# A change to a kernel

A Trainium2 kernel in raw Bass. Each change is traced through the code before it is run; then its result is given, and at the end why.

## The inputs

From the reference program:

~~~python
kernel_name = 'mk_prb_d2_jaxref_r8_f9c1cd'
~~~

The reference program's inputs, by name, type and shape:

~~~text
L0_attn_x: float32 [32, 256, 128]
L0_attn_Wq: float32 [128, 128]
L0_attn_bq: float32 [128]
L0_attn_Wdown: float32 [128, 32]
L0_attn_bdown: float32 [32]
L0_attn_Wup: float32 [32, 256]
L0_attn_bup: float32 [256]
L0_attn_Wout: float32 [128, 128]
L0_attn_bout: float32 [128]
L0_ffn_W_gate: float32 [128, 8]
L0_ffn_W_in: float32 [8, 128, 512]
L0_ffn_b_in: float32 [8, 512]
L0_ffn_W_out: float32 [8, 512, 128]
L0_ffn_b_out: float32 [8, 128]
L1_attn_W_in: float32 [128, 384]
L1_attn_b_in: float32 [384]
L1_attn_k0: float32 [1, 128, 128]
L1_attn_k1: float32 [1, 128, 128]
L1_attn_gamma: float32 [128]
L1_attn_beta: float32 [128]
L1_attn_W_out: float32 [128, 128]
L1_attn_b_out: float32 [128]
L1_ffn_gate_w: float32 [8, 128]
L1_ffn_w1: float32 [8, 128, 512]
L1_ffn_b1: float32 [8, 512]
L1_ffn_w2: float32 [8, 512, 128]
L1_ffn_b2: float32 [8, 128]
~~~

## The kernel

This version passes the check below. Parts that the changes do not touch are left out, as marked.

~~~python
import concourse.bass as bass
from concourse import mybir
from contextlib import ExitStack
P = 128
BATCH, TIME, D = 32, 256, 128
BLKS = TIME // P
NT = BATCH * BLKS
H, DH = 16, 8
LAT = 32
E, HID = 8, 512
MK = HID // P
FT = 256
FR = FT // P
NF = 2 * NT * P // FT + E - 1
NFL = NF
DR = D + 2
FILL = 8
NFILL = -(-NF * FT // (FILL * P))
TOKS = NT * P
TAPS = 128
SCALE = float(DH) ** -0.5
EPS = 1e-5
BIG = 3.0e38
C_ID, C_TRI, C_R8, C_THR, C_IOTA = 0, P, 2 * P, 2 * P + E, 2 * P + E + NT * P // FT
C_END = C_IOTA + NFL + 2
NTHR = NT * P // FT
W_Q, W_G0, W_O0, W_IN1, W_G1, W_O1, W_GAM, W_BET, W_END = 0, 128, 136, 264, 648, 656, 784, 785, 786
R_END = 1024
B_QKV, B_O0, B_IN1, B_O1, B_END = 0, 3 * D, 4 * D, 7 * D, 8 * D
WCAT = HID + MK * D + MK
NPAIR = NT // 2
NG = NT // 4
OWN = 11
H_DVE = 4
T_FIRST = 10
QKV_APART = T_FIRST + 2
HEADS_APART = T_FIRST - 3
def tiles_of(b):
    f0, f1 = (7 * (b - T_FIRST + i) // 2 for i in range(2))
    return [f for f in range(max(f0, 0), min(f1, NF))]
def qkv_at(b):
    return () if b < T_FIRST else (1, 2) if b == T_FIRST else (0, 1)
FIRST = tuple((j, j + 16) for j in range(0, NT, 16))
ROWS_PARTS = 4
TAGS_EARLY = 48
ADD_POOL = 6
COUNTS_AT = 7
LAST_STEP = max(NPAIR + 3, T_FIRST + 2 * NF // 7)
def mixed_layers(nc, x, consts, w128, w32, rows, moe0, bout0, moe1, bout1, kpad0, kpad1, out):
    fp32, bf16, i32, u32 = mybir.dt.float32, mybir.dt.bfloat16, mybir.dt.int32, mybir.dt.uint32
    ALU, ACT, AX = mybir.AluOpType, mybir.ActivationFunctionType, mybir.AxisListType
    ds = bass.ds
    ctx = ExitStack()
    with ctx:
        def sb(name, shape, dt=fp32):
            return ctx.enter_context(nc.sbuf_tensor(name, shape, dt))
        def sem(name):
            return ctx.enter_context(nc.semaphore(name))
        def dram(name, shape, dt=fp32):
            return nc.dram_tensor(name, shape, dt, kind="Internal").ap()
        sorted_x = [dram(f"sorted_x{n}", (NFILL * FILL * P, DR)) for n in range(2)]
        y_d = [dram(f"y_tok{n}", (2 * TOKS + FILL * P, D)) for n in range(2)]
        xt_d = dram("xt_d", (NG, P, 4 * P))
        bo3_d = [dram(f"bo3_{n}", (3, E * D), bf16) for n in range(2)]
        b3_d = dram("b3_d", (3, B_END), bf16)
        res_d = dram("res_d", (P, NT * D))
        X = sb("X", [P, NT, D])
        XN = sb("XN", [P, NT, DR])
        BG = sb("BG", [P, 16384])
        FF = sb("FF", [P, 8736])
        TPB = sb("TPB", [P, 3072 + FILL * DR])
# ... lines 72 to 89 left out
        tmp = sb("tmp", [P, 2, NT])
        wt = sb("wt", [P, 2, NT])
        small = sb("small", [P, 6, E])
        best = sb("best", [P, 6, NT])
        idx = sb("idx", [P, 2, NT], u32)
        eid = sb("eid", [P, NFL], i32)
# ... lines 96 to 99 left out
        rank8 = cst[:, C_R8:C_R8 + E]
# ... lines 101 to 105 left out
        S = BG[:, 13312:14336].rearrange("p (s n) -> p s n", s=2)
# ... lines 107 to 109 left out
        O = BG[:, 14432:14688]
        On = BG[:, 14688:15456].rearrange("p (s n) -> p s n", s=3)
        OT = BG[:, 15456:15712]
# ... lines 113 to 123 left out
        V = BG[:, 0:8192]
        X1 = BG[:, 8192:16384]
        R = X1.rearrange("p (j d) -> p j d", d=D)
# ... lines 127 to 136 left out
        HT = FF[:, 0:8192].rearrange("p (g n) -> p g n", g=NG)
# ... lines 138 to 140 left out
        rts = [[a[:, i * 512:(i + 1) * 512].rearrange("p (j e) -> p j e", e=E) for i in range(7)] for a in (FF, TPB)]
# ... lines 142 to 144 left out
        ps = [ctx.enter_context(nc.psum_tensor(f"ps{i}", [P, 512], fp32)) for i in range(8)]
        psH = ps[0:4]
        psT, psY, psQ, psA = ps[4:8]
# ... lines 148 to 178 left out
        s_xt = sem("xT_ready")
        s_gate = sem("gate_logits")
        s_xtst = [sem(f"xT_stored{i}") for i in range(8)]
        s_ex = sem("gate_exp")
        s_rin = sem("route_exp_in")
        s_tot = sem("route_totals")
        s_rank = sem("route_counts_in")
# ... lines 186 to 200 left out
        s_qkv = sem("qkv_ready")
        s_pp = sem("pool_product_halves")
        s_own = sem("vector_products_ready")
        s_S = sem("scores_psum")
        s_sub = sem("scores_ready")
        s_exp = sem("probs_ready")
        s_pv = sem("values_weighted")
        s_on = sem("heads_ready")
        s_ot = sem("heads_transposed")
        s_otsb = sem("headsT_ready")
        s_ao = sem("attention_out_psum")
        s_xup = sem("attention_added")
        s_comb = sem("combined")
        s_resst = sem("x1_stored")
        s_resld = sem("x1_loaded")
        s_hg = sem("gate_rows_of_scalar")
        s_hd = sem("gate_rows_of_vector")
        s_xnr = sem("layer1_rows_ready")
        s_rev = sem("reversed_times_ready")
        s_pps = sem("projection_psum")
        s_pev = sem("projection_ready")
        s_gps = sem("second_gate_psum")
        s_gev = sem("second_gate_ready")
        s_tp = [sem(f"toeplitz_loaded{i}") for i in range(3)]
        s_cmm = sem("conv_psum")
        s_cev = sem("conv_ready")
        s_cg = sem("conv_gathered")
        s_ctr = sem("conv_transposed")
        s_cT = sem("convT_ready")
        s_ops = sem("conv_out_psum")
        s_oev = sem("conv_out_added")
        s_out = sem("out_stored")
        block = ctx.enter_context(nc.Block())
        x_v = x.rearrange("b (k p) d -> p k b d", p=P)
        out_v = out.rearrange("b (k p) d -> p k b d", p=P)
        sx_v = [t[0:NF * FT, :].rearrange("(f p r) d -> f p (r d)", p=P, r=FR) for t in sorted_x]
        fill_v = [t.rearrange("(c p r) d -> c p (r d)", p=P, r=FILL) for t in sorted_x]
        y_v = [t[0:2 * TOKS, :].rearrange("(p n) d -> p (n d)", p=P) for t in y_d]
        moe, bout_d, kpad = [moe0, moe1], [bout0, bout1], [kpad0, kpad1]
        YW = 8 * 2 * D
        def by_dve(g):
            return g % 4 == 3 or g % 4 == 1 and g < NG // 2
        def gate_rows(g):
            return (xg, xT)[g % 2][:, (g // 2) % 2, :]
        def outputs(layer, i):
            return Y0f[:, i, :, :] if layer == 0 and i < 4 else Y0[:, i % 4, :, :]
        def qkv_bank(m, t):
            return (psT, psY)[t] if m < QKV_APART else psQ
        def hidden_bank(G, half):
            return psH[(2 * G + half) % 3]
        def heads_bank(b):
            return psQ if b < HEADS_APART else psH[3]
        def wait(eng, s, n):
            if n > 0:
                eng.wait_ge(s, n)
        def qk_product(eng, b, t, h0=0, n=H):
            q = qkv[:, b % 4, t, h0 * DH:(h0 + n) * DH].rearrange("p (h e) -> p h e", h=n)
            k = qkv[:, b % 4, t, D:2 * D].rearrange("p (g e) -> p g e", g=H)
            o = t * 2048 + h0 * D
            return eng.tensor_tensor(
                prod[:, b % 2, o:o + n * D].rearrange("p (h g e) -> p h g e", h=n, g=H),
                q[:, :, None, :].to_broadcast([P, n, H, DH]), k[:, None, :, :].to_broadcast([P, n, H, DH]), ALU.mult)
        @block.sync
        def _(sp):
# ... lines 265 to 268 left out
            def fill(layer, c):
                sp.dma_start(fill_v[layer][c, :, :], pat).then_inc(s_zf[layer], 16)
            def load_xp(m):
                wait(sp, s_qps, 2 * (m - 4) + 2)
                sp.dma_start(xp[:, m % 4, :], xt_pairs[m // 2, m % 2, :, :]).then_inc(s_xp[m % 4], 16)
# ... lines 274 to 287 left out
            def load_rows(layer, f):
                G = layer * NF + f
                sp.dma_start(xs[:, G % 4, :, :].rearrange("p r n -> p (r n)"), sx_v[layer][f, :, :])\
                    .then_inc(s_xs[G % 4], 16)
            def load_weights(layer, f):
                G = layer * NF + f
                e = sp.value_load(eid[0:1, f:f + 1], min_val=0, max_val=E - 1)
                sp.dma_start(wc[:, G % 4, :], moe[layer][ds(e, 1), :, :].rearrange("a p n -> p (a n)"))\
                    .then_inc(s_w[G % 4], 16)
                sp.dma_start(bo[0:3, G % 4, :], bo3_d[layer][:, ds(e * D, D)]).then_inc(s_w[G % 4], 16)
            def first_tiles(layer):
                sp.wait_ge(s_route, layer + 1)
                for f in range(4):
                    load_weights(layer, f)
                sp.wait_ge(s_sc[0], 16 * 2 * TAGS_EARLY * (layer + 1))
                sp.wait_ge(s_sc[1], 16 * 2 * (NT - TAGS_EARLY) * (layer + 1))
                for f in range(4):
                    load_rows(layer, f)
            def tile_ahead(layer, f):
                sp.wait_ge(s_yev, layer * NF + f - 3)
                load_rows(layer, f)
                load_weights(layer, f)
            def store_out(i):
                sp.wait_ge(s_oev, 2 * i + 2)
                sp.wait_ge(s_comb, 8 + i + 1)
                k, b0 = i // 4, (i % 4) * 8
                sp.dma_start(out_v[:, k, b0:b0 + 8, :], R[:, 8 * i:8 * i + 8, :]).then_inc(s_out, 16)
            def load_outputs(layer):
# ... lines 316 to 318 left out
                for i in range(8):
                    if layer == 0 and i == 4:
                        sp.wait_ge(s_sub, NPAIR)
                    if layer == 1 and i == 0:
                        sp.wait_ge(s_cg, NG)
                    wait(sp, s_comb, 8 + i - 3 if layer == 1 and i >= 4 else 0)
                    sp.dma_start(outputs(layer, i).rearrange("p c n -> p (c n)"),
                                 y_v[layer][:, i * YW:(i + 1) * YW]).then_inc(s_yl[i], 16)
# ... lines 327 to 344 left out
            def conv_matrices(cv):
                for n in range(D // 8):
                    N = 16 * cv + n
                    wait(sp, s_cmm, N - 2)
                    if N == 2:
                        sp.wait_ge(s_gps, NG)
                    src = bass.AP(kpad[cv].tensor, n * (8 * 3 * TAPS) + cv, [[1, P], [3 * TAPS, 8], [1, 2 * P]])
                    sp.dma_start(tp[N % 3], src).then_inc(s_tp[N % 3], 16)
# ... lines 353 to 372 left out
        def _(pool):
            psteps = [0]
            def plink(ins):
                psteps[0] += 1
                ins.then_inc(s_pst, 1)
                pool.wait_ge(s_pst, psteps[0])
# ... lines 379 to 382 left out
            def split(dst, src, left):
                plink(pool.tensor_copy(dst[:, 0, :], src))
                plink(pool.tensor_tensor(left, src, dst[:, 0, :], ALU.subtract))
                plink(pool.tensor_copy(dst[:, 1, :], left))
                plink(pool.tensor_tensor(left, left, dst[:, 1, :], ALU.subtract))
                plink(pool.tensor_copy(dst[:, 2, :], left))
            pool.wait_ge(s_bf, 48)
# ... lines 390 to 400 left out
            pool.wait_ge(s_b3st, 64)
            for c0, c1 in ((0, B_IN1), (B_O1, B_END)):
                pool.dma_start(b3[0:3, c0:c1], b3_d[:, c0:c1]).then_inc(s_b3, 16)
            pool.wait_ge(s_inf, 1)
            split(in3, inf, inr)
            pool.dma_start(b3_d[:, B_IN1:B_O1].rearrange("(a i) n -> a i n", a=1), in3).then_inc(s_b3xst, 16)
            pool.wait_ge(s_b3xst, 16)
            pool.dma_start(b3[0:3, B_IN1:B_O1], b3_d[:, B_IN1:B_O1]).then_inc(s_b3x, 16)
            def beside_tensor_engine(layer, n):
                if layer == 0:
                    if n >= 14 and n % 6 == 2:
                        b, half = divmod((n - 14) // 6, 2)
                        if half:
                            wait(pool, s_pv, b)
                        else:
                            pool.wait_ge(s_own, b + 2)
                elif n < 34:
                    if n >= 6 and n % 4 == 2:
                        pool.wait_ge(s_pps, min(14 + n // 2, NT // 2))
                elif n >= 40 and n % 6 == 4:
                    pool.wait_ge(s_cmm, min((n - 40) // 3 + 1, 2 * D // 8))
            def scatter(layer):
                pool.wait_ge(s_zf[layer], 16 * NFILL)
                if layer == 1:
                    pool.wait_ge(s_xnr, ROWS_PARTS)
                for k in range(2):
                    pool.wait_ge(s_rows, 2 * layer + k + 1)
                    for part, (j0, j1) in enumerate(((0, TAGS_EARLY), (TAGS_EARLY, NT))):
                        wait(pool, s_sc[part], 16 * (j1 - j0) * (2 * layer + k))
                        pool.tensor_copy(XN[:, j0:j1, D + 1], wt[:, k, j0:j1])
                        plink(pool.tensor_copy(XN[:, j0:j1, D].bitcast(u32), tags[:, k, j0:j1]))
                        for j in range(j0, j1):
                            beside_tensor_engine(layer, k * NT + j)
                            pool.indirect_dma_start(
                                sorted_x[layer], bass.IndirectOffsetOnAxis(ap=idx[:, k, j:j + 1], axis=0),
                                XN[:, j, :], None).then_inc(s_sc[part], 16)
            def scatter_outputs(layer, f):
                G = layer * NF + f
                pool.wait_ge(s_yev, G + 1)
                for r in range(FR):
                    pool.indirect_dma_start(
                        y_d[layer], bass.IndirectOffsetOnAxis(ap=yidx[:, G % 4, r:r + 1], axis=0),
                        ys[:, G % 4, r * D:(r + 1) * D], None).then_inc(s_ysc[G % 4], 16)
            scatter(0)
            for b in range(OWN - 1, LAST_STEP + 1):
                late = [f - 3 for f in tiles_of(b) if f >= 3]
                if b + 1 < NPAIR:
                    pool.wait_ge(s_qkv, 2 * (b + 1) + 2)
                    pool.wait_ge(s_sub, b + 1)
                    qk_product(pool, b + 1, 0).then_inc(s_pp, 1)
# ... lines 451 to 461 left out
            for q in range(3):
                pool.wait_ge(s_shift, q + 1)
                for j in range(16 * q, 16 * q + 16):
                    t = pool.tensor_scalar(XN[:, j, 0:D], X[:, j, :], rstd[:, 0, j:j + 1], shift[:, 0, j:j + 1],
                                           ALU.mult, ALU.add)
                t.then_inc(s_xnr, 1)
            scatter(1)
            for f in range(NF):
                scatter_outputs(1, f)
        @block.scalar
        def _(act):
# ... lines 473 to 479 left out
            def copy_xT(layer, g):
                G = layer * NG + g
                act.wait_ge(s_tr, G + 1)
                if layer == 0:
                    wait(act, s_gate, G - 7)
                    wait(act, s_xtst[g % 8], 16 * (g // 8))
                    act.copy(xT0[:, g % 8, :], psH[g % 2][:, :]).then_inc(s_xt, 1)
                else:
                    act.copy(HT[:, g, :], psH[g % 4][:, :]).then_inc(s_xt, 1)
            def std_dev(n, j0, j1, norms):
                act.wait_ge(s_var, n)
                act.activation(sdev[:, 0:norms, j0:j1], var[:, 0:norms, j0:j1], ACT.Sqrt).then_inc(s_rstd, 1)
            def rows_T(layer, f):
                G = layer * NF + f
                act.wait_ge(s_XT, G + 1)
                wait(act, s_H, 2 * (G - 2) + 2)
                act.copy(xsT[:, G % 2, :], psT[:, 0:FT]).then_inc(s_xsT, 1)
            def gelus(layer, f):
                G = layer * NF + f
                wait(act, s_Y, G - 1)
                for m in range(MK):
                    if m % 2 == 0:
                        act.wait_ge(s_H, 2 * G + 1 + m // 2)
                    g = act.activation(hT[:, G % 2, m, :], hidden_bank(G, m // 2)[:, (m % 2) * FT:(m % 2 + 1) * FT],
                                       ACT.Gelu, bias=wc[:, G % 4, HID + MK * D + m:HID + MK * D + m + 1])
                g.then_inc(s_gelu, 1)
            def expert_evac(layer, f):
                G = layer * NF + f
                act.wait_ge(s_Y, G + 1)
                wait(act, s_ysc[G % 4], 32 * (G // 4))
                act.copy(yidx[:, G % 4, :], xs[:, G % 4, :, D].bitcast(u32))
                for r in range(FR):
                    t = act.activation(ys[:, G % 4, r * D:(r + 1) * D], psY[:, r * D:(r + 1) * D], ACT.Copy,
                                       scale=xs[:, G % 4, r, D + 1:D + 2])
                t.then_inc(s_yev, 1)
# ... lines 515 to 528 left out
            def pair_heads(b):
                act.wait_ge(s_ot, b + 1)
                wait(act, s_ao, b)
                act.copy(OT, heads_bank(b)[:, 0:256]).then_inc(s_otsb, 1)
            def pair_exp(b):
                act.wait_ge(s_sub, b + 1)
                wait(act, s_pv, b)
                act.activation(psP[:, :], S[:, b % 2, :], ACT.Exp, scale=SCALE).then_inc(s_exp, 1)
            std_dev(1, *FIRST[0], 1)
            std_dev(2, *FIRST[1], 1)
# ... lines 539 to 549 left out
            for m in range(2):
                for t in range(2):
                    evac_qkv(m, t)
            act.wait_ge(s_rin, 1)
            act.activation(best[:, 4, :], best[:, 4, :], ACT.Exp).then_inc(s_ex, 1)
            for b in range(LAST_STEP + 1):
                tiles = tiles_of(b)
                if b == T_FIRST:
                    rows_T(0, 0)
                    rows_T(0, 1)
                for c in range(max(len(tiles), 3)):
                    if c < len(tiles):
                        gelus(0, tiles[c])
                    if b + 2 < NPAIR and c in qkv_at(b):
                        evac_qkv(b + 2, qkv_at(b).index(c))
                    if c == (1 if b < T_FIRST else 2) and b < NPAIR:
                        pair_exp(b)
                    if c < len(tiles) and tiles[c] > 0:
                        expert_evac(0, tiles[c] - 1)
                    if c < len(tiles) and tiles[c] + 2 < NF:
                        rows_T(0, tiles[c] + 2)
                    if c < len(tiles) and tiles[c] == NF - 1:
                        expert_evac(0, NF - 1)
                    if b + 2 < NPAIR and b < T_FIRST and c == 2:
                        for t in range(2):
                            evac_qkv(b + 2, t)
                    if c == max(len(tiles), 3) - 1 and 3 <= b < NPAIR + 3:
                        pair_heads(b - 3)
            def norm_rows(dst, j, n):
                return act.activation(dst, X[:, j, :], ACT.Identity, scale=rstd[:, n, j:j + 1], bias=shift[:, n, j:j + 1])
            std_dev(5, 0, 16, 2)
            for q in range(4):
                act.wait_ge(s_shift, q + 1)
                for g in range(4 * q, 4 * q + 4):
                    if not by_dve(g):
                        wait(act, s_tr, NG + g - 3 if g >= 4 else 0)
                        for k in range(4):
                            t = norm_rows(gate_rows(g)[:, k * D:(k + 1) * D], 4 * g + k, 1)
                        t.then_inc(s_hg, 1)
                for g in range(4 * q, 4 * q + 3):
                    copy_xT(1, g)
                if q < 3:
                    std_dev(6 + q, 16 * q + 16, 16 * q + 32, 2)
                copy_xT(1, 4 * q + 3)
            def reverse(g):
                act.copy(xT[:, g % 2, :].rearrange("p (k n) -> p k n", k=4),
                         HT[:, g, :].rearrange("p (k n) -> p k n", k=4)[:, :, ::-1]).then_inc(s_rev, 1)
            act.wait_ge(s_xt, 2 * NG)
            reverse(0)
            reverse(1)
            act.wait_ge(s_rin, 2)
            lg = rts[1][6].rearrange("p j e -> p (j e)")
            act.activation(lg, lg, ACT.Exp).then_inc(s_ex, 1)
            act.wait_ge(s_comb, 8)
            for u in range(NT // 2):
                act.wait_ge(s_pps, u + 1)
                act.copy(VX1j[:, 2 * u:2 * u + 2, :], psV[u % 4][:, :].rearrange("p (j n) -> p j n", j=2))\
                    .then_inc(s_pev, 1)
                if u % 2 == 1 and u // 2 + 2 < NG:
                    reverse(u // 2 + 2)
            rows_T(1, 0)
            rows_T(1, 1)
            for f in range(NF):
                gelus(1, f)
                if f > 0:
                    expert_evac(1, f - 1)
                if f + 2 < NF:
                    rows_T(1, f + 2)
            expert_evac(1, NF - 1)
            def out_T(g):
                act.wait_ge(s_ctr, g + 1)
                wait(act, s_ops, g - 1)
                act.copy(xT[:, g % 2, :], psH[g % 2][:, :]).then_inc(s_cT, 1)
            for g in range(NG):
                out_T(g)
        @block.tensor
        def _(pe):
# ... lines 627 to 629 left out
            def key_value(row):
                kv = row.rearrange("p (g e) -> p g e", g=H)
                return ((0, kv[:, :, 0:DH]), (D, kv[:, :, DH:2 * DH].rearrange("p g e -> p e g")))
            for c0, w in key_value(w3s[:, P:P + 2 * D]):
                t = pe.matmul(psT[:, c0:c0 + D], w3s[:, 0:P], w, start=True, stop=True)
# ... lines 635 to 639 left out
            t.then_inc(s_bps, 1)
            pe.matmul(psA[0:1, 0:3 * D], w1s[:, W_BET:W_BET + 1], w1s[:, W_IN1:W_IN1 + 3 * D], start=True, stop=False)
            pe.matmul(psA[0:1, 0:3 * D], ones[0:1, 0:1], rws[:, B_IN1:B_IN1 + 3 * D], start=False, stop=True)\
                .then_inc(s_inps, 1)
            def transposes_and_gates(layer, wg):
# ... lines 645 to 649 left out
                def gates(g):
                    pe.wait_ge(s_xt, NG * layer + g + 1)
                    if layer == 0 and g == 12:
                        pe.wait_ge(s_inf, 1)
                    for k in range(4):
                        j = 4 * g + k
                        bank, c0 = (psQ, j * E) if j < 48 else (psA, (j - 48) * E)
                        n = min(P, 512 - c0)
                        src = xT0[:, g % 8, :] if layer == 0 else HT[:, g, :]
                        t = pe.matmul(bank[:, c0:c0 + n], src[:, k * P:(k + 1) * P],
                                      w1s[:, wg:wg + n], start=True, stop=True)
                    t.then_inc(s_gate, 1)
                for g in range(NG):
                    if layer == 0:
# ... lines 664 to 666 left out
                    else:
                        bank = psH[g % 4]
                        made = len([n for n in range(g + 1) if by_dve(n) == by_dve(g)])
                        pe.wait_ge(s_hd if by_dve(g) else s_hg, made)
                        wait(pe, s_xt, NG + g - 3 if g >= 4 else 0)
                    for k in range(4):
                        src = XN[:, 4 * g + k, 0:D] if layer == 0 else gate_rows(g)[:, k * D:(k + 1) * D]
# ... lines 674 to 678 left out
            def route_counts(layer):
                pe.wait_ge(s_rank, layer + 1)
                pe.matmul(psA[:, 0:E], tri, small[:, 0, :], start=True, stop=True)
                pe.matmul(psA[:, E:2 * E], ones[:, :], small[:, 0, :], start=True, stop=True).then_inc(s_tot, 1)
            def rows_X(layer, f):
                G = layer * NF + f
                pe.wait_ge(s_xs[G % 4], 16 * (G // 4 + 1))
                wait(pe, s_xsT, G)
                for r in range(FR):
                    t = pe.transpose(psT[:, r * P:(r + 1) * P], xs[:, G % 4, r, 0:D], ident)
                t.then_inc(s_XT, 1)
            def hidden(layer, f):
                G = layer * NF + f
# ... lines 692 to 703 left out
            def expert_out(layer, f):
                G = layer * NF + f
                pe.wait_ge(s_gelu, G + 1)
                wait(pe, s_yev, G)
                pe.matmul(psY[:, 0:FT].rearrange("p (r d) -> p r d", r=FR), ones3[:, :],
                          bo[:, G % 4, None, :].to_broadcast([P, FR, D]), start=True, stop=False)
                for r in range(FR):
                    for m in range(MK):
                        t = pe.matmul(psY[:, r * P:(r + 1) * P], hT[:, G % 2, m, r * P:(r + 1) * P],
                                      wc[:, G % 4, HID + m * D:HID + (m + 1) * D],
                                      start=False, stop=(r == FR - 1 and m == MK - 1))
                t.then_inc(s_Y, 1)
            def heads_T(b):
                pe.wait_ge(s_on, b + 1)
                wait(pe, s_xup, b)
                if b == HEADS_APART:
                    pe.wait_ge(s_sub, OWN - 1)
                for t in range(2):
                    i = pe.transpose(heads_bank(b)[:, t * P:(t + 1) * P], On[:, b % 3, t * P:(t + 1) * P], ident)
                i.then_inc(s_ot, 1)
            def heads_out(b):
                pe.wait_ge(s_otsb, b + 1)
                pe.matmul(heads_bank(b)[:, 0:256].rearrange("p (t d) -> p t d", t=2), ones3[:, :],
                          b3[:, None, B_O0:B_O0 + D].to_broadcast([P, 2, D]), start=True, stop=False)
                for t in range(2):
                    i = pe.matmul(heads_bank(b)[:, t * P:(t + 1) * P], OT[:, t * P:(t + 1) * P],
                                  w1s[:, W_O0:W_O0 + D], start=False, stop=(t == 1))
                i.then_inc(s_ao, 1)
            def sum_products(b):
                pe.wait_ge(s_own, b + 1)
                wait(pe, s_sub, b - 1)
                pr = prod[:, b % 2, :].rearrange("p (t e n) -> p e t n", t=2, e=DH)
                for e in range(DH):
                    t = pe.matmul(psS[b % 2][:, :].rearrange("p (t n) -> p t n", t=2), ident, pr[:, e, :, :],
                                  start=(e == 0), stop=(e == DH - 1))
                t.then_inc(s_S, 1)
# ... lines 740 to 800 left out
            def project_gate2(g):
                wait(pe, s_gev, g - 1)
                bank = psH[2 + g % 2]
                pe.matmul(bank[:, :].rearrange("p (k d) -> p k d", k=4), ones3[:, :],
                          b3[:, None, B_IN1 + 2 * D:B_IN1 + 3 * D].to_broadcast([P, 4, D]), start=True, stop=False)
                for k in range(4):
                    t = pe.matmul(bank[:, k * P:(k + 1) * P], HT[:, g, k * P:(k + 1) * P],
                                  w1s[:, W_IN1 + 2 * D:W_IN1 + 3 * D], start=False, stop=(k == 3))
                t.then_inc(s_gps, 1)
# ... lines 810 to 820 left out
            def convolution(cv):
                diag = P if cv == 0 else 0
                for n in range(D // 8):
                    N = 16 * cv + n
# ... lines 825 to 847 left out
            def out_tiles_T(g):
                pe.wait_ge(s_cg, g + 1)
                wait(pe, s_cT, g - 1)
                for k in range(4):
                    t = pe.transpose(psH[g % 2][:, k * P:(k + 1) * P], X[:, 4 * g + k, :], ident)
                t.then_inc(s_ctr, 1)
            def out_project(g):
                pe.wait_ge(s_cT, g + 1)
                wait(pe, s_oev, g - 3)
                bank = psO[g % 4]
                pe.matmul(bank[:, :].rearrange("p (k d) -> p k d", k=4), ones3[:, :],
                          b3[:, None, B_O1:B_O1 + D].to_broadcast([P, 4, D]), start=True, stop=False)
                for k in range(4):
                    t = pe.matmul(bank[:, k * P:(k + 1) * P], xT[:, g % 2, k * P:(k + 1) * P],
                                  w1s[:, W_O1:W_O1 + D], start=False, stop=(k == 3))
                t.then_inc(s_ops, 1)
# ... lines 864 to 869 left out
        def _(dve):
            steps = [0]
            def mark(ins):
                steps[0] += 1
                ins.then_inc(s_v, 1)
                return steps[0]
            def link(ins):
                dve.wait_ge(s_v, mark(ins))
            def stats_of(src, j0, j1, loads=False):
                for j in range(j0, j1):
                    if loads and j % 16 == 0:
                        dve.wait_ge(s_x[j // 16], 16)
                    t = dve.bn_stats(stats[:, j, :], src[:, j, :])
                link(t)
            def variance(j0, j1, norms):
                me, qe, mo, qo = (stats[:, j0:j1, i] for i in (1, 2, 4, 5))
                mn, rv, tm = mean[:, j0:j1], rawv[:, j0:j1], tmp[:, 0, j0:j1]
                dve.tensor_tensor(mn, me, mo, ALU.add)
                dve.tensor_tensor(rv, qe, qo, ALU.add)
                link(dve.tensor_tensor(tm, me, mo, ALU.subtract))
                link(dve.scalar_tensor_tensor(out=tm, in0=tm, scalar=0.25, in1=tm, op0=ALU.mult, op1=ALU.mult))
                link(dve.scalar_tensor_tensor(out=rv, in0=rv, scalar=1.0 / D, in1=tm, op0=ALU.mult, op1=ALU.add))
                t = dve.tensor_scalar(var[:, 0, j0:j1], rv, 1.0, EPS, ALU.mult, ALU.add)
                if norms == 2:
                    t = dve.tensor_scalar(var[:, 1, j0:j1], rv, 1.0 + EPS, EPS * EPS, ALU.mult, ALU.add)
                t.then_inc(s_var, 1)
            def inverse_root(n, j0, j1, norms):
                r, v, t, sd = (a[:, 0:norms, j0:j1] for a in (rstd, var, tmp, sdev))
                dve.wait_ge(s_var, n)
                dve.wait_ge(s_rstd, n)
                link(dve.reciprocal(r, sd))
                link(dve.tensor_tensor(t, r, r, ALU.mult))
                link(dve.scalar_tensor_tensor(out=t, in0=t, scalar=-0.5, in1=v, op0=ALU.mult, op1=ALU.mult))
                link(dve.scalar_tensor_tensor(out=r, in0=t, scalar=1.5, in1=r, op0=ALU.add, op1=ALU.mult))
                return dve.scalar_tensor_tensor(
                    out=shift[:, 0:norms, j0:j1], in0=mean[:, None, j0:j1].to_broadcast([P, norms, j1 - j0]), scalar=-0.5,
                    in1=r, op0=ALU.mult, op1=ALU.mult)
            def norm_rows(j):
                return dve.tensor_scalar(XN[:, j, 0:D], X[:, j, :], rstd[:, 0, j:j + 1], shift[:, 0, j:j + 1],
                                         ALU.mult, ALU.add)
            def normalise(j0, j1):
                for j in range(j0, j1):
                    t = norm_rows(j)
                    if j % 4 == 3:
                        t.then_inc(s_xn, 1)
            m1, m2, k1, k2, ta, tb = (best[:, i, :] for i in range(6))
            base, tot, nt, end, off = (small[:, i, :] for i in range(1, 6))
            def bt(ap, n):
                return ap[:, :, None].to_broadcast([P, NT, n])
            def be(ap):
                return ap[:, None, :].to_broadcast([P, NT, E])
            def route_scores(layer):
                dve.wait_ge(s_gate, NG * (layer + 1))
                first = psQ[:, 0:48 * E].rearrange("p (j e) -> p j e", e=E)
                rest = psA[:, 0:16 * E].rearrange("p (j e) -> p j e", e=E)
                if layer == 0:
                    rt_L = rts[0][0]
                    dve.tensor_copy(rt_L[:, 0:48, :], first)
                    link(dve.tensor_copy(rt_L[:, 48:NT, :], rest))
                else:
                    rt_X, ratio = rts[1][6], best[:, 5, :]
                    dve.tensor_tensor(rt_X[:, 0:48, :], first, ratio[:, 0:48, None].to_broadcast([P, 48, E]), ALU.mult)
                    link(dve.tensor_tensor(rt_X[:, 48:NT, :], rest, ratio[:, 48:NT, None].to_broadcast([P, 16, E]),
                                           ALU.mult))
                    link(dve.tensor_reduce(m1, rt_X, AX.X, ALU.max))
                    link(dve.tensor_tensor(rt_X, rt_X, bt(m1, E), ALU.subtract))
                    dve.sem_inc(s_rin, 1)
            def route_softmax():
                rt_L, rt_X = rts[1][0], rts[1][6]
                dve.wait_ge(s_ex, 2)
                link(dve.tensor_reduce(m1, rt_X, AX.X, ALU.add))
                link(dve.reciprocal(m2, m1))
                link(dve.tensor_tensor(rt_L, rt_X, bt(m2, E), ALU.mult))
            def route_best(layer, n):
                rt_L, oh1, oh2, t0 = rts[layer][0:4]
                m, k, oh = ((m1, k1, oh1), (m2, k2, oh2))[n]
                link(dve.tensor_reduce(m, rt_L, AX.X, ALU.max))
                link(dve.tensor_tensor(t0, rt_L, bt(m, E), ALU.is_equal))
                link(dve.tensor_tensor(t0, t0, be(rank8), ALU.mult))
                link(dve.tensor_reduce(k, t0, AX.X, ALU.max))
                link(dve.tensor_tensor(oh, be(rank8), bt(k, E), ALU.is_equal))
                if n == 0:
                    link(dve.scalar_tensor_tensor(out=rt_L, in0=oh, scalar=-BIG, in1=rt_L, op0=ALU.mult, op1=ALU.add))
            def route_weights(layer):
                if layer == 0:
                    dve.wait_ge(s_ex, 1)
                    link(dve.tensor_scalar(tb, ta, 1.0, None, ALU.add))
                    link(dve.reciprocal(wt[:, 0, :], tb))
                    link(dve.tensor_tensor(wt[:, 1, :], ta, wt[:, 0, :], ALU.mult))
                else:
                    link(dve.tensor_tensor(ta, m1, m2, ALU.add))
                    link(dve.tensor_scalar(ta, ta, 1e-9, None, ALU.add))
                    link(dve.reciprocal(tb, ta))
                    dve.tensor_tensor(wt[:, 0, :], m1, tb, ALU.mult)
                    link(dve.tensor_tensor(wt[:, 1, :], m2, tb, ALU.mult))
            def route_ranks(layer):
                _, oh1, oh2, _, Mk, C, _ = rts[layer]
                if layer == 0:
                    link(dve.tensor_tensor(ta, m2, m1, ALU.subtract))
                    dve.sem_inc(s_rin, 1)
                link(dve.tensor_tensor(Mk, oh1, oh2, ALU.add))
                for e in range(E):
                    sc = dve.tensor_tensor_scan(C[:, :, e], ones[:, 0:NT], Mk[:, :, e], 0.0, ALU.mult, ALU.add)
                link(sc)
                dve.tensor_copy(small[:, 0, :], C[:, NT - 1, :]).then_inc(s_rank, 1)
            def route_offsets(layer):
                C, rcmp = rts[layer][5], rcmps[layer]
                dve.wait_ge(s_tot, layer + 1)
                link(dve.tensor_copy(small[:, 1:3, :].rearrange("p a e -> p (a e)"), psA[:, 0:2 * E]))
                cmp = rcmp[:, 0:E * NTHR].rearrange("p (e q) -> p e q", e=E)
                link(dve.tensor_tensor(cmp, tot[:, :, None].to_broadcast([P, E, NTHR]),
                                       thr[:, None, :].to_broadcast([P, E, NTHR]), ALU.is_gt))
                link(dve.tensor_reduce(nt, cmp, AX.X, ALU.add))
                link(dve.tensor_tensor_scan(end, ones[:, 0:E], nt, 0.0, ALU.mult, ALU.add))
                link(dve.tensor_tensor(off, end, nt, ALU.subtract))
                link(dve.tensor_scalar(off, off, float(FT), -1.0, ALU.mult, ALU.add))
                link(dve.tensor_tensor(off, off, base, ALU.add))
                link(dve.tensor_tensor(C, C, be(off), ALU.add))
            def route_rows(layer):
                rt_L, oh1, oh2, t0, _, C, _ = rts[layer]
                rcmp = rcmps[layer]
                for k, oh in ((0, oh1), (1, oh2)):
                    link(dve.tensor_tensor(t0, C, oh, ALU.mult))
                    link(dve.tensor_reduce(ta, t0, AX.X, ALU.add))
                    dve.tensor_copy(idx[:, k, :], ta).then_inc(s_rows, 1)
                dve.wait_ge(s_rows, 2 * layer + 2)
                ecmp = rcmp[:, 0:NFL * E].rearrange("p (f e) -> p f e", e=E)
                link(dve.tensor_tensor(ecmp, iota[:, :, None].to_broadcast([P, NFL, E]),
                                       end[:, None, :].to_broadcast([P, NFL, E]), ALU.is_ge))
                ef = rt_L.rearrange("p j e -> p (j e)")[:, 0:NFL]
                link(dve.tensor_reduce(ef, ecmp, AX.X, ALU.add))
                dve.tensor_scalar(eid[:, :], ef, float(E - 1), None, ALU.min).then_inc(s_route, 1)
            def own_product(b):
                dve.wait_ge(s_qkv, 2 * b + 2)
                n = DH // 2
                for t in range(2):
                    for e0 in (0, n):
# ... lines 1007 to 1009 left out
                        i = dve.tensor_tensor(
                            prod[:, b % 2, o:o + n * H * H].rearrange("p (e h g) -> p e h g", e=n, h=H),
                            q[:, :, :, None].to_broadcast([P, n, H, H]), k[:, :, None, :].to_broadcast([P, n, H, H]),
                            ALU.mult)
                i.then_inc(s_own, 1)
            mine, divided = {}, {}
            def scores(b):
# ... lines 1017 to 1032 left out
                link(dve.tensor_reduce(Mx, raw, AX.X, ALU.max))
                dve.tensor_tensor(S3, raw, Mx[:, :, None].to_broadcast([P, 2 * H, H]), ALU.subtract).then_inc(s_sub, 1)
            def add_heads(b):
                dve.wait_ge(s_ao, b + 1)
                xv = X[:, 2 * b:2 * b + 2, :].rearrange("p a d -> p (a d)")
                dve.tensor_tensor(xv, xv, heads_bank(b)[:, 0:256], ALU.add).then_inc(s_xup, 1)
            def weighted(b):
# ... lines 1040 to 1051 left out
                dve.wait_ge(s_v, summed)
                inverted = mark(dve.reciprocal(Rc, Sm))
                if b >= 3:
                    add_heads(b - 3)
                dve.wait_ge(s_pv, b + 1)
                reduced = mark(dve.tensor_reduce(O, prodv.rearrange("p (n g) -> p n g", g=H), AX.X, ALU.add))
                divided[b] = max(inverted, reduced)
                if not OWN - 1 <= b < NPAIR - 2:
                    by_sums(b)
            def by_sums(b):
                dve.wait_ge(s_v, divided[b])
                wait(dve, s_ot, b - 2)
                dve.tensor_tensor(On[:, b % 3, :].rearrange("p (n e) -> p n e", e=DH), O.rearrange("p (n e) -> p n e", e=DH),
                                  Rc[:, :, None].to_broadcast([P, 2 * H, DH]), ALU.mult).then_inc(s_on, 1)
            def combine(layer, dst, i):
                dve.wait_ge(s_yl[i], 16 * (layer + 1))
                y = outputs(layer, i)
                dv = dst[:, 8 * i:8 * i + 8, :]
                link(dve.tensor_tensor(dv, dv, y[:, :, D:2 * D], ALU.add))
                dve.tensor_tensor(dv, dv, y[:, :, 0:D], ALU.add).then_inc(s_comb, 1)
                dve.wait_ge(s_comb, 8 * layer + i + 1)
# ... lines 1073 to 1078 left out
            dve.wait_ge(s_w3, 16)
            dve.tensor_copy(bdn[:, :], w3s[:, P + 2 * D:P + 2 * D + 1].to_broadcast([LAT, P])).then_inc(s_set, 1)
            def first_stats(n):
                stats_of(X, *FIRST[n], loads=True)
                variance(*FIRST[n], 1)
            def first_rows(n):
                link(inverse_root(n + 1, *FIRST[n], 1))
                normalise(*FIRST[n])
            first_stats(0)
            first_stats(1)
            first_rows(0)
            dve.wait_ge(s_bps, 1)
            dve.tensor_copy(kvf, psY[0:1, 0:2 * D]).then_inc(s_kv, 1)
            dve.wait_ge(s_inps, 1)
            dve.tensor_copy(inf, psA[0:1, 0:3 * D]).then_inc(s_inf, 1)
            first_rows(1)
            dve.wait_ge(s_wps, 1)
            dve.tensor_copy(wqkv[:, 0:D], w1s[:, W_Q:W_Q + D])
            dve.tensor_copy(wqkv[:, D:3 * D], psT[:, 0:2 * D]).then_inc(s_set, 1)
            for n in (2, 3):
                first_stats(n)
                first_rows(n)
            route_scores(0)
            route_best(0, 0)
            route_best(0, 1)
            route_ranks(0)
            route_weights(0)
            route_offsets(0)
            route_rows(0)
            for s in range(8):
                dve.wait_ge(s_xtst[s], 16 * (NG // 8))
            own_product(0)
            dve.wait_ge(s_bo3st, 32)
            dve.wait_ge(s_b3xst, 16)
            for b in range(NPAIR + 1):
                if b + 1 < OWN:
                    own_product(b + 1)
                if b < NPAIR:
                    scores(b)
                if b >= 1:
                    weighted(b - 1)
            for b in (NPAIR - 3, NPAIR - 2):
                add_heads(b)
            for q in range(4):
                for i in (2 * q, 2 * q + 1):
                    if i < ADD_POOL:
                        dve.wait_ge(s_comb, i + 1)
                    else:
                        combine(0, X, i)
                stats_of(X, 16 * q, 16 * q + 16)
                if q == 0:
                    add_heads(NPAIR - 1)
                variance(16 * q, 16 * q + 16, 2)
                inverse_root(5 + q, 16 * q, 16 * q + 16, 2).then_inc(s_shift, 1)
                dve.wait_ge(s_shift, q + 1)
                for g in (4 * q + 1, 4 * q + 3):
                    if by_dve(g):
                        wait(dve, s_tr, NG + g - 3 if g >= 4 else 0)
                        for k in range(4):
                            j = 4 * g + k
                            t = dve.tensor_scalar(gate_rows(g)[:, k * D:(k + 1) * D], X[:, j, :], rstd[:, 1, j:j + 1],
                                                  shift[:, 1, j:j + 1], ALU.mult, ALU.add)
                        t.then_inc(s_hd, 1)
            ratio = best[:, 5, :]
            link(dve.tensor_tensor(ratio, rstd[:, 0, :], rstd[:, 1, :], ALU.mult))
            link(dve.tensor_tensor(ratio, ratio, var[:, 1, :], ALU.mult))
            for j in range(48, NT):
                t = norm_rows(j)
            t.then_inc(s_xnr, 1)
            route_scores(1)
            route_softmax()
            route_best(1, 0)
            route_best(1, 1)
            route_ranks(1)
            route_weights(1)
            route_offsets(1)
            route_rows(1)
            dve.wait_ge(s_xnr, ROWS_PARTS)
            dve.wait_ge(s_tr, 2 * NG)
            dve.wait_ge(s_resst, 16 * 8)
            for g in range(NG):
                dve.wait_ge(s_gps, g + 1)
                dve.tensor_copy(X2j[:, 4 * g:4 * g + 4, :], psH[2 + g % 2][:, :].rearrange("p (j n) -> p j n", j=4))\
                    .then_inc(s_gev, 1)
            def conv_gate(cv, n, gate):
                dve.wait_ge(s_cmm, 16 * cv + n + 1)
                sl = slice(512 * n, 512 * n + 512)
                dve.tensor_tensor(V[:, sl], psC[n % 2][:, :], gate[:, sl], ALU.mult).then_inc(s_cev, 1)
            dve.wait_ge(s_pev, NT // 2)
            dve.wait_ge(s_gev, NG)
            for n in range(D // 8):
                conv_gate(0, n, X1)
            for n in range(D // 8):
                conv_gate(1, n, X2)
            dve.wait_ge(s_cev, 32)
            for g in range(NG):
                dve.tensor_copy(X[:, 4 * g:4 * g + 4, :], Vj[:, 4 * g:4 * g + 4, :]).then_inc(s_cg, 1)
# ... lines 1176 to 1180 left out
            def block_out(g):
                dve.wait_ge(s_ops, g + 1)
                rv = R[:, 4 * g:4 * g + 4, :].rearrange("p a d -> p (a d)")
                dve.tensor_tensor(rv, rv, psO[g % 4][:, :], ALU.add).then_inc(s_oev, 1)
# ... lines 1185 to 1192 left out
def kernel(**inputs):
# ... lines 1194 to 1198 left out
    consts = _np.concatenate([
        _np.eye(P), _np.triu(_np.ones((P, P)), 1), _np.tile(_np.arange(E, 0, -1), (P, 1)),
        _np.tile(FT * _np.arange(NTHR), (P, 1)), _np.tile(_np.arange(NFL), (P, 1)),
        -1.0 * (_np.arange(P)[:, None] >= [[1, 2]])], 1).astype(_np.float32)
    def experts(w_in, b_in, w_out):
        return _np.concatenate([w_in, w_out.reshape(E, MK, P, D).transpose(0, 2, 1, 3).reshape(E, P, MK * D),
                                b_in.reshape(E, MK, P).transpose(0, 2, 1)], 2)
    def padded(k):
        return _np.pad(k, ((0, 0), (TAPS, TAPS)))
    arrays = {
        "x": a["L0_attn_x"],
# ... lines 1210 to 1225 left out
    args = [nc.dram_tensor(k, v.shape, _mybir.dt.from_np(v.dtype), kind="ExternalInput").ap()
            for k, v in arrays.items()]
    out = nc.dram_tensor("out_0", (BATCH, TIME, D), _mybir.dt.float32, kind="ExternalOutput").ap()
# ... lines 1229 to 1231 left out
~~~

## The check

Each version is built for the chip and then run in the instruction-level simulator with its race detector on. The run must end, and the outputs must be finite and agree with the reference within bounds. A version can fail by a data race, a semaphore race, a deadlock, NaN or inf, wrong values, a read of memory that it has not written, or a refusal by the build. The simulator fills memory that was never written with NaN and refuses most reads of bytes that still belong to an earlier tile.

## Change 1, to the kernel above

~~~diff
--- before.py
+++ after.py
@@ -41,10 +41,10 @@
 def qkv_at(b):
     return () if b < T_FIRST else (1, 2) if b == T_FIRST else (0, 1)
 FIRST = tuple((j, j + 16) for j in range(0, NT, 16))
-ROWS_PARTS = 4
+ROWS_PARTS = 3
 TAGS_EARLY = 48
 ADD_POOL = 6
-COUNTS_AT = 7
+COUNTS_AT = 5
 LAST_STEP = max(NPAIR + 3, T_FIRST + 2 * NF // 7)
 def mixed_layers(nc, x, consts, w128, w32, rows, moe0, bout0, moe1, bout1, kpad0, kpad1, out):
     fp32, bf16, i32, u32 = mybir.dt.float32, mybir.dt.bfloat16, mybir.dt.int32, mybir.dt.uint32
@@ -216,6 +216,7 @@
         s_hg = sem("gate_rows_of_scalar")
         s_hd = sem("gate_rows_of_vector")
         s_xnr = sem("layer1_rows_ready")
+        s_xnl = sem("late_layer1_rows_ready")
         s_rev = sem("reversed_times_ready")
         s_pps = sem("projection_psum")
         s_pev = sem("projection_ready")
@@ -429,6 +430,8 @@
                         wait(pool, s_sc[part], 16 * (j1 - j0) * (2 * layer + k))
                         pool.tensor_copy(XN[:, j0:j1, D + 1], wt[:, k, j0:j1])
                         plink(pool.tensor_copy(XN[:, j0:j1, D].bitcast(u32), tags[:, k, j0:j1]))
+                        if layer == 1 and part == 1:
+                            pool.wait_ge(s_xnl, 1)
                         for j in range(j0, j1):
                             beside_tensor_engine(layer, k * NT + j)
                             pool.indirect_dma_start(
@@ -602,6 +605,9 @@
             act.activation(lg, lg, ACT.Exp).then_inc(s_ex, 1)
             act.wait_ge(s_comb, 8)
             for u in range(NT // 2):
+                if u == 1:
+                    act.wait_ge(s_rin, 3)
+                    act.activation(best[:, 4, :], best[:, 4, :], ACT.Exp).then_inc(s_ex, 1)
                 act.wait_ge(s_pps, u + 1)
                 act.copy(VX1j[:, 2 * u:2 * u + 2, :], psV[u % 4][:, :].rearrange("p (j n) -> p j n", j=2))\
                     .then_inc(s_pev, 1)
@@ -918,28 +924,40 @@
                 return ap[:, :, None].to_broadcast([P, NT, n])
             def be(ap):
                 return ap[:, None, :].to_broadcast([P, NT, E])
-            def route_scores(layer):
-                dve.wait_ge(s_gate, NG * (layer + 1))
+            def route_scores():
+                dve.wait_ge(s_gate, NG)
                 first = psQ[:, 0:48 * E].rearrange("p (j e) -> p j e", e=E)
                 rest = psA[:, 0:16 * E].rearrange("p (j e) -> p j e", e=E)
-                if layer == 0:
-                    rt_L = rts[0][0]
-                    dve.tensor_copy(rt_L[:, 0:48, :], first)
-                    link(dve.tensor_copy(rt_L[:, 48:NT, :], rest))
-                else:
-                    rt_X, ratio = rts[1][6], best[:, 5, :]
-                    dve.tensor_tensor(rt_X[:, 0:48, :], first, ratio[:, 0:48, None].to_broadcast([P, 48, E]), ALU.mult)
-                    link(dve.tensor_tensor(rt_X[:, 48:NT, :], rest, ratio[:, 48:NT, None].to_broadcast([P, 16, E]),
-                                           ALU.mult))
-                    link(dve.tensor_reduce(m1, rt_X, AX.X, ALU.max))
-                    link(dve.tensor_tensor(rt_X, rt_X, bt(m1, E), ALU.subtract))
+                rt_L = rts[0][0]
+                dve.tensor_copy(rt_L[:, 0:48, :], first)
+                link(dve.tensor_copy(rt_L[:, 48:NT, :], rest))
+            def choose(j0, j1):
+                n = j1 - j0
+                L, oh1, oh2, t0, Mk, _, Xm = (a[:, j0:j1, :] for a in rts[1])
+                v1, v2, c1, c2, dl, ra = (best[:, i, j0:j1] for i in range(6))
+                logits = (psQ[:, 0:48 * E] if j0 == 0 else psA[:, 0:16 * E]).rearrange("p (j e) -> p j e", e=E)
+                ranks = rank8[:, None, :].to_broadcast([P, n, E])
+                def bn(ap):
+                    return ap[:, :, None].to_broadcast([P, n, E])
+                dve.wait_ge(s_gate, NG + j1 // 4)
+                link(dve.tensor_tensor(L, logits, bn(ra), ALU.mult))
+                link(dve.tensor_reduce(v1, L, AX.X, ALU.max))
+                link(dve.tensor_tensor(Xm, L, bn(v1), ALU.subtract))
+                if j1 == NT:
                     dve.sem_inc(s_rin, 1)
-            def route_softmax():
-                rt_L, rt_X = rts[1][0], rts[1][6]
-                dve.wait_ge(s_ex, 2)
-                link(dve.tensor_reduce(m1, rt_X, AX.X, ALU.add))
-                link(dve.reciprocal(m2, m1))
-                link(dve.tensor_tensor(rt_L, rt_X, bt(m2, E), ALU.mult))
+                for v, c, oh in ((v1, c1, oh1), (v2, c2, oh2)):
+                    if oh is oh2:
+                        link(dve.tensor_reduce(v, L, AX.X, ALU.max))
+                    link(dve.tensor_tensor(t0, L, bn(v), ALU.is_equal))
+                    link(dve.tensor_tensor(t0, t0, ranks, ALU.mult))
+                    link(dve.tensor_reduce(c, t0, AX.X, ALU.max))
+                    link(dve.tensor_tensor(oh, ranks, bn(c), ALU.is_equal))
+                    if oh is oh1:
+                        link(dve.scalar_tensor_tensor(out=L, in0=oh, scalar=-BIG, in1=L, op0=ALU.mult, op1=ALU.add))
+                link(dve.tensor_tensor(dl, v2, v1, ALU.subtract))
+                if j1 == NT:
+                    dve.sem_inc(s_rin, 1)
+                link(dve.tensor_tensor(Mk, oh1, oh2, ALU.add))
             def route_best(layer, n):
                 rt_L, oh1, oh2, t0 = rts[layer][0:4]
                 m, k, oh = ((m1, k1, oh1), (m2, k2, oh2))[n]
@@ -957,17 +975,18 @@
                     link(dve.reciprocal(wt[:, 0, :], tb))
                     link(dve.tensor_tensor(wt[:, 1, :], ta, wt[:, 0, :], ALU.mult))
                 else:
-                    link(dve.tensor_tensor(ta, m1, m2, ALU.add))
-                    link(dve.tensor_scalar(ta, ta, 1e-9, None, ALU.add))
-                    link(dve.reciprocal(tb, ta))
-                    dve.tensor_tensor(wt[:, 0, :], m1, tb, ALU.mult)
-                    link(dve.tensor_tensor(wt[:, 1, :], m2, tb, ALU.mult))
+                    dve.wait_ge(s_ex, 3)
+                    link(dve.tensor_reduce(m1, rts[1][6], AX.X, ALU.add))
+                    link(dve.scalar_tensor_tensor(out=m1, in0=m1, scalar=1e-9, in1=ta, op0=ALU.mult, op1=ALU.add))
+                    link(dve.tensor_scalar(m1, m1, 1.0, None, ALU.add))
+                    link(dve.reciprocal(wt[:, 0, :], m1))
+                    link(dve.tensor_tensor(wt[:, 1, :], ta, wt[:, 0, :], ALU.mult))
             def route_ranks(layer):
                 _, oh1, oh2, _, Mk, C, _ = rts[layer]
                 if layer == 0:
                     link(dve.tensor_tensor(ta, m2, m1, ALU.subtract))
                     dve.sem_inc(s_rin, 1)
-                link(dve.tensor_tensor(Mk, oh1, oh2, ALU.add))
+                    link(dve.tensor_tensor(Mk, oh1, oh2, ALU.add))
                 for e in range(E):
                     sc = dve.tensor_tensor_scan(C[:, :, e], ones[:, 0:NT], Mk[:, :, e], 0.0, ALU.mult, ALU.add)
                 link(sc)
@@ -1098,7 +1117,7 @@
             for n in (2, 3):
                 first_stats(n)
                 first_rows(n)
-            route_scores(0)
+            route_scores()
             route_best(0, 0)
             route_best(0, 1)
             route_ranks(0)
@@ -1142,18 +1161,17 @@
             ratio = best[:, 5, :]
             link(dve.tensor_tensor(ratio, rstd[:, 0, :], rstd[:, 1, :], ALU.mult))
             link(dve.tensor_tensor(ratio, ratio, var[:, 1, :], ALU.mult))
-            for j in range(48, NT):
-                t = norm_rows(j)
-            t.then_inc(s_xnr, 1)
-            route_scores(1)
-            route_softmax()
-            route_best(1, 0)
-            route_best(1, 1)
+            choose(0, TAGS_EARLY)
+            choose(TAGS_EARLY, NT)
             route_ranks(1)
             route_weights(1)
             route_offsets(1)
             route_rows(1)
+            for j in range(TAGS_EARLY, NT):
+                t = norm_rows(j)
+            t.then_inc(s_xnl, 1)
             dve.wait_ge(s_xnr, ROWS_PARTS)
+            dve.wait_ge(s_xnl, 1)
             dve.wait_ge(s_tr, 2 * NG)
             dve.wait_ge(s_resst, 16 * 8)
             for g in range(NG):
~~~

### Trace

1. The diff, hunk by hunk.
 - Constants: `ROWS_PARTS` goes 4 to 3 and `COUNTS_AT` 7 to 5.
 - Semaphores: `s_xnl` is added.
 - Pool `scatter`: layer 1, part 1 waits `s_xnl` >= 1.
 - Scalar: at `u == 1` it waits `s_rin` >= 3, takes Exp of `best[:, 4, :]` in place and increments `s_ex`.
 - Vector: `route_scores` keeps layer 0 only. `route_softmax` goes. `choose(j0, j1)` is new: it reads psQ or psA and writes slices of `rts[1]` (TPB columns) and of `best`.
 - `route_weights(1)` has a new formula behind `s_ex` >= 3. `route_ranks` forms Mk for layer 0 only.
 - Main sequence: rows 48 to 63 of XN are normalised after `route_rows(1)` and signalled on `s_xnl`.

2. Row counts. The printed increments of `s_xnr` are now Pool's three, one for each q in 0..2, after rows 0-15, 16-31 and 32-47. The removed `t.then_inc(s_xnr, 1)` was the fourth. Both printed waits use `ROWS_PARTS` = 3, so they can be met, and they cover exactly rows 0 to 47. The old fourth part is `s_xnl` = 1, incremented by the norm of j = 63. Vector runs its queue in FIFO order, so that completion follows j = 48 to 62.

3. Can Pool send a row of 48..63 too early? For k = 0, part 1, Pool copies tags and weights into columns D and D+1, then meets `pool.wait_ge(s_xnl, 1)` before the first `indirect_dma_start` with j = 48. Vector writes `XN[:, j, 0:D]`, columns 0 to 127, and Pool writes columns 128 and 129, so the two never share bytes. The later k = 1 pass finds the wait already met. The layer-0 scatters that read these XN rows finished earlier: `first_tiles(0)` waits for all of `s_sc` before loading the tiles whose outputs feed `combine`.

4. Is X still the right source for the late rows? `norm_rows` reads X, rstd and shift. The next printed overwrite candidate on Vector is `X2j`, which follows `dve.wait_ge(s_xnl, 1)`; the copy into X for `s_cg` is far later on the same engine. rstd and shift have no printed writer after the fourth `inverse_root`, whose `s_shift` was waited on.

5. PSUM at the earlier read. `choose(0, 48)` waits `NG + 48 // 4` = 16 + 12 = 28. Gates for j < 48 go to psQ, that is g = 0 to 11, and g = 11 raises `s_gate` to 28. Its last matmul, j = 47, has c0 = 376 and n = min(128, 136) = 128, ending at 504, inside psQ. Groups 12 to 15 write psA only. So no gate matmul into psQ remains when Vector reads columns 0 to 383. `choose(48, 64)` waits 16 + 16 = 32, after the last gate in psA. TensorE matmuls complete in program order, as the Trainium skill's TensorE page says, so the increment on the last of four covers all four. Could `route_counts(1)` then hit psA during the read? It waits `s_rank` >= 2, raised after both `choose` calls.

6. Operands and slices. `rts[1]` has seven arrays; the unpacking takes L, oh1, oh2, t0, Mk, a skipped C, and Xm. Each is sliced to n = 48 or 16 rows of 8. `L = logits * ratio` has one PSUM tensor and one SBUF tensor, within the one-PSUM-input limit of the Trainium skill's PSUM page. All operands start at partition 0. `best[:, 5, :]` holds ratio, linked before `choose`; `v1, v2, c1, c2, dl` use planes 0 to 4 and leave plane 5 alone. Every read-after-write in `choose` sits behind a `link`. The two calls together fill Mk for all 64 tiles before `route_ranks(1)` scans it.

7. `s_rin` and `s_ex`. Layer 0 leaves both at 1. In `choose(48, 64)` the first `dve.sem_inc(s_rin, 1)` makes 2, after the linked Xm; the first call's Xm is also linked earlier. Scalar then takes Exp of all 512 columns of `rts[1][6]`, and Vector touches Xm no more until the weights. The second increment makes 3, after the linked `dl`. Scalar at u = 1 takes Exp of plane 4 and raises `s_ex` to 3. Between them Vector does Mk, the scans and `small`, none of which touch plane 4. `dve.wait_ge(s_ex, 3)` covers both Exps, since Scalar is FIFO and each carries its own increment. `route_rows` overwrites `ta` only afterwards.

8. Do these waits form a cycle? Scalar reaches u = 1 after u = 0, which needs `s_pps` = 1 from TensorE; `reverse(0)` and `reverse(1)` are already issued. `s_rin` = 3 needs only gates and Vector. TensorE's counts need `s_rank`, which precedes the `s_ex` wait on Vector. Vector's `s_gev` copies come after `route_offsets`, so the counts must precede a third `project_gate2`; the use of `COUNTS_AT` is left out. Seven to five looks like an earlier place, and if it counts projection steps, Scalar has only to evacuate u = 0 and 1 with no dependence on the counts. Pool at n = 40 waits on a convolution, but the late norms wait for nothing of Pool's after the three row parts. No printed cycle.

9. Values. With S the sum of exp(l - l1) and r = exp(l2 - l1), the old weight is (1/S) / ((1 + r)/S + 1e-9) = 1 / (1 + r + 1e-9 S). The new lines form `1e-9 * m1 + ta`, add 1 and take the reciprocal, then multiply by r for the second. They agree. Choosing on logits keeps the softmax order. The mask adds -3e38 to a logit, which stays finite, and 0 times -BIG adds nothing elsewhere. Xm is formed before the mask.

10. Bytes of TPB. At `s_gate` = 28 groups 13 to 15 may still use `gate_rows`, that is xg and xT, while `choose(0, 48)` now writes `rts[1]` slices; formerly all gates were done. Do xg or xT lie in TPB columns 0 to 3583? Their definitions are left out, as are tp, `rcmps` and psV, so no overlap is shown. `rcmps[1]` is first written in `route_offsets`, after the last read of Xm, so a share with it would be harmless. `eid`, the last route result, is written after every read of `rts[1]`, so the late norms do not extend that life.

11. Weighing. The riskiest new accesses are the late writes of XN rows 48 to 63, closed by `pool.wait_ge(s_xnl, 1)`, and the early read of psQ, closed by `dve.wait_ge(s_gate, NG + j1 // 4)` at 28. What stays open is only the unseen placement in step 10, where a data race would be the form. The printed lines show no fault; the forecast is a pass.

Verdict before the run: it passes the check (chance of passing: 80 in 100).

### Result

The version passed the check. It also gave the right result on a Trainium2 chip.

## Why change 1 passed

A near version failed with a semaphore race:

~~~text
SemaphoreRace: DVE (I-14976) increments semaphore 196:layer1_rows_ready from 3 to 4 and is not ordered after Pool (I-4460)'s wait for it >= 3, which can be met by Pool (I-4422) (incremented it to 1), Pool (I-4439) (incremented it to 2), Pool (I-4456) (incremented it to 3) and also by Pool (I-4422) (incremented it to 1), Pool (I-4439) (incremented it to 2) and this update: on hardware the wait may pass after either.
~~~

From that version to this one:

~~~diff
--- before.py
+++ after.py
@@ -42,5 +42,5 @@
     return () if b < T_FIRST else (1, 2) if b == T_FIRST else (0, 1)
 FIRST = tuple((j, j + 16) for j in range(0, NT, 16))
-ROWS_PARTS = 4
+ROWS_PARTS = 3
 TAGS_EARLY = 48
 ADD_POOL = 6
@@ -217,4 +217,5 @@
         s_hd = sem("gate_rows_of_vector")
         s_xnr = sem("layer1_rows_ready")
+        s_xnl = sem("late_layer1_rows_ready")
         s_rev = sem("reversed_times_ready")
         s_pps = sem("projection_psum")
@@ -423,5 +424,5 @@
                 pool.wait_ge(s_zf[layer], 16 * NFILL)
                 if layer == 1:
-                    pool.wait_ge(s_xnr, ROWS_PARTS - 1)
+                    pool.wait_ge(s_xnr, ROWS_PARTS)
                 for k in range(2):
                     pool.wait_ge(s_rows, 2 * layer + k + 1)
@@ -431,5 +432,5 @@
                         plink(pool.tensor_copy(XN[:, j0:j1, D].bitcast(u32), tags[:, k, j0:j1]))
                         if layer == 1 and part == 1:
-                            pool.wait_ge(s_xnr, ROWS_PARTS)
+                            pool.wait_ge(s_xnl, 1)
                         for j in range(j0, j1):
                             beside_tensor_engine(layer, k * NT + j)
@@ -1169,6 +1170,7 @@
             for j in range(TAGS_EARLY, NT):
                 t = norm_rows(j)
-            t.then_inc(s_xnr, 1)
+            t.then_inc(s_xnl, 1)
             dve.wait_ge(s_xnr, ROWS_PARTS)
+            dve.wait_ge(s_xnl, 1)
             dve.wait_ge(s_tr, 2 * NG)
             dve.wait_ge(s_resst, 16 * 8)
~~~

The place most easily broken was the signal for rows 48 to 63, which Vector now normalises late. Pool's layer-1 scatter meets `pool.wait_ge(s_xnr, ROWS_PARTS)` before it sends any row, and Pool itself raises `s_xnr` three times, once for each q in 0..2.

In the near version Vector raised the same semaphore: `t.then_inc(s_xnr, 1)`. Pool's wait there was `ROWS_PARTS - 1` = 3. The message says that 3 can be met by Pool's three updates (I-4422, I-4439, I-4456), or by the first two and Vector's I-14976, which nothing orders after the wait. In the second case the wait would pass with the third Pool part, rows 32 to 47, not signalled.

The rule comes from the message: a wait must not be reachable by different sets of unordered increments. This version gives Vector's part its own `s_xnl` and sets `ROWS_PARTS = 3`, so every printed increment of `s_xnr` is Pool's and a wait for 3 needs all of them. `pool.wait_ge(s_xnl, 1)` has one producer and stands before the first `indirect_dma_start` of a row from 48 on. Vector's own later waits are split in the same way.

In the starting kernel Vector also raised `s_xnr`, but the printed waits were for the full 4, which only all four increments meet.

The trace in hindsight. Steps 2 and 3 decided it: step 2 found three increments of `s_xnr`, all Pool's, against waits for 3, and step 3 placed `pool.wait_ge(s_xnl, 1)` before row 48 is sent. Step 2 did not say outright that a second producer's increment, ordered neither after the wait for 3 nor after the increments it counts, would race, which is what the near version's message shows.

Step 8 guessed at the use of `COUNTS_AT`, and step 10 rested on the left-out places of xg, xT and psV. The pass settles both doubts for the simulator: no cycle of waits and no race on those bytes was reported. On the chip, the right result was observed.

To carry over. When part of a semaphore's producers moves later and a wait is lowered to cover only the rest, check that increments from the other engine cannot make up the lowered count; a separate semaphore per producer settles it here.
